# A change to a kernel

A Trainium2 kernel in Tile for eight cores. Each change is traced through the code before it is run; then its result is given, and at the end why.

## The inputs

From the reference program:

~~~python
kernel_name = 'mk_seq_preln_d1_jaxref_r4_509993'
~~~

The reference program's inputs, by name, type and shape, before any split over the cores:

~~~text
L0_attn_x: bfloat16 [4, 1024, 256]
L0_attn_qkv_w: bfloat16 [768, 256]
L0_attn_qkv_b: bfloat16 [768]
L0_attn_proj_w: bfloat16 [256, 256]
L0_attn_proj_b: bfloat16 [256]
L0_ffn_centroids: bfloat16 [8, 256]
L0_ffn_ln_g: bfloat16 [8, 256]
L0_ffn_ln_b: bfloat16 [8, 256]
L0_ffn_w1: bfloat16 [8, 1024, 256]
L0_ffn_b1: bfloat16 [8, 1024]
L0_ffn_w2: bfloat16 [8, 256, 1024]
L0_ffn_b2: bfloat16 [8, 256]
~~~

## The kernel

This version passes the check below. Parts that the changes do not touch are left out, as marked.

~~~python
import contextlib
import numpy as np
import concourse.bass as bass
import concourse.tile as tile
from concourse import mybir
from concourse.kernels.custom_comms.mesh import tile_mesh_allgather_device
from concourse.libnrt import PhysicalAddress, get_dma_mask_from_physical, logical_to_physical_core_id
BF = mybir.dt.bfloat16
F32 = mybir.dt.float32
I16 = mybir.dt.int16
I32 = mybir.dt.int32
ACTF = mybir.ActivationFunctionType
OP = mybir.AluOpType
AX = mybir.AxisListType
P = 128
D = 256
H = 16
S = 1024
Q = 512
E = 8
F = 1024
C = 64
WCOLS = 4360
GROUPS = [list(range(8))]
EPS = 1e-5
SLACK = 0.35
AFILL = 0.5
OVER = 0.5
SAFE = 4 * (70 / 72) ** 2
OVN = C + 0.5
SHARD = ("core_a", "core_b", "hbm")
def input_shard_spec():
    return {
        "L0_attn_x": (("core_a", "core_b"), None, None),
        "L0_ffn_w1": (SHARD, None, None),
        "L0_ffn_w2": (SHARD, None, None),
        "L0_ffn_b1": (SHARD, None),
        "L0_ffn_b2": (SHARD, None),
        "L0_ffn_ln_g": (SHARD, None),
        "L0_ffn_ln_b": (SHARD, None),
    }
def _tables():
    import ml_dtypes
    bf = ml_dtypes.bfloat16
    half = 8
    freqs = 1.0 / 10000.0 ** (np.arange(half, dtype=np.float64) / half)
    pos = np.arange(S, dtype=np.float64)
    ang = pos[:, None] * freqs[None, :]
    row = np.zeros((32, S))
    row[0:8] = np.cos(ang).T
    row[8:16] = np.cos(ang).T
    row[16:24] = np.sin(ang).T
    row[24:32] = np.sin(ang).T
    csk = np.tile(row, (4, 1))
    r = np.arange(P)[:, None]
    c = np.arange(64)[None, :]
    capq = np.stack([
        np.concatenate([np.where(r <= 2 * c + p, 1.0, 0.0), csk[:, p::2], 2.0 * r + p], axis=1) for p in range(2)
    ])
    perm = np.zeros((P, 256))
    for h in range(8):
        for r_ in range(16):
            perm[h * 16 + r_, h * 32 + r_] = 1.0
        for r_ in range(8):
            perm[h * 16 + 8 + r_, h * 32 + 16 + r_] = -1.0
            perm[h * 16 + r_, h * 32 + 24 + r_] = 1.0
    ident = np.eye(P)
    dup = np.zeros((P, P))
    lsel = np.zeros((P, 4))
    for j in range(4):
        lsel[32 * j + 16, j] = 1.0
        for r_ in range(32):
            dup[32 * j + r_ % 16, 32 * j + r_] = 1.0
            dup[32 * j + 16 + r_ % 16, 32 * j + r_] = 1.0
    upper = (np.arange(P)[:, None] < np.arange(P)[None, :]).astype(np.float64)
    row0 = np.zeros((P, P))
    row0[0] = 1.0
    off = np.tile(256.0 * np.arange(E), (P, 2))
    hm = (np.arange(P)[:, None] // 32 == np.arange(16)[None, :] % 4).astype(np.float64)
    ioe = np.tile(8.0 - np.arange(E), (P, 2))
    consta = np.concatenate([ident, perm, dup], axis=1).astype(bf)
    constb = np.concatenate([upper, np.ones((P, P)), row0, lsel, off, ioe, hm], axis=1).astype(bf)
    slots = np.tile((np.arange(E)[:, None] * 256 + np.arange(C)[None, :]).reshape(1, -1), (P, 1)).astype(np.int16)
    return dict(csk=csk.astype(bf), capq=capq.astype(bf), consta=consta, constb=constb, slots=slots)
def kernel(tc: tile.TileContext, ins: dict, outs: list) -> None:
    nc = tc.nc
    out = outs[0]
    T = {k: nc.inline_tensor(v, name="tab_" + k) for k, v in _tables().items()}
    par = nc.sync.snap(nc.sync.partition_id() % 2, min_val=0, max_val=1)
    parq = nc.tensor.snap(nc.tensor.partition_id() % 2, min_val=0, max_val=1)
    x = ins["L0_attn_x"]
    qkv_w = ins["L0_attn_qkv_w"]
    with contextlib.ExitStack() as es:
        cp = es.enter_context(tc.sbuf_pool(name="const", bufs=1))
        wk = es.enter_context(tc.sbuf_pool(name="work", bufs=2))
        pp = es.enter_context(tc.sbuf_pool(name="pexp", bufs=4))
        psS = es.enter_context(tc.psum_pool(name="psS", bufs=2))
        psO = es.enter_context(tc.psum_pool(name="psO", bufs=1))
        psM = es.enter_context(tc.psum_pool(name="psM", bufs=3))
        def sb(shape, dt, name, pool=cp, **kw):
            kw.setdefault("tag", name)
            return pool.tile(shape, dt, name=name, **kw)
        def M(shape=(P, 512), dt=F32):
            return psM.tile(list(shape), dt, name="M")
        warm = sb([P, 1], F32, "warm")
        nc.vector.memset(warm[:], 0.0)
        zero = sb([P, P], BF, "zero")
        nc.vector.memset(zero[:], 0.0)
        mhalf = sb([P, 4], F32, "mhalf")
        nc.vector.memset(mhalf[:], -0.5)
        xk = sb([P, 8, D], BF, "xk")
        xv = x[0].rearrange("(t p) d -> p t d", p=P)
        nc.sync.dma_start(out=xk[:, 0:4, :], in_=xv[:, 0:4, :])
        wq = sb([P, 6, D], BF, "wq")
        wqv = qkv_w.rearrange("(t p) d -> p t d", p=P)
        nc.scalar.dma_start(out=wq[:, 0:4, :], in_=wqv[:, 0:4, :])
        ca = sb([P, 512], BF, "ca")
        nc.sync.dma_start(out=ca[:], in_=T["consta"][:, :])
        ident, perm, dup = ca[:, 0:128], ca[:, 128:384], ca[:, 384:512]
        bq = sb([6, P], BF, "bq")
        nc.sync.dma_start(out=bq[:], in_=ins["L0_attn_qkv_b"].rearrange("(t p) -> t p", p=P))
        w1n = sb([P, 8, D], BF, "w1n")
        nc.scalar.dma_start(out=w1n[:], in_=ins["L0_ffn_w1"][0].rearrange("(t p) d -> p t d", p=P))
        gb = sb([2, D], BF, "gb")
        nc.sync.dma_start(out=gb[0:1, :], in_=ins["L0_ffn_ln_g"][:, :])
        nc.sync.dma_start(out=gb[1:2, :], in_=ins["L0_ffn_ln_b"][:, :])
        b1o = sb([8, P], BF, "b1o")
        nc.sync.dma_start(out=b1o[:], in_=ins["L0_ffn_b1"][0].rearrange("(t p) -> t p", p=P))
        csk = sb([P, S], BF, "csk")
        nc.sync.dma_start(out=csk[:, 0:512], in_=T["csk"][:, 0:512])
        capq = sb([P, 64 + Q + 1], BF, "capq")
        nc.sync.dma_start(out=capq[:], in_=T["capq"][bass.ds(par, 1)].rearrange("o p c -> p (o c)"))
        cap, csq = capq[:, 0:64], capq[:, 64:64 + Q]
        nc.sync.dma_start(out=wq[:, 4:6, :], in_=wqv[:, 4:6, :])
        vb = sb([P, D], BF, "vb")
        nc.sync.dma_start(out=vb[:], in_=ins["L0_attn_qkv_b"][512:768].partition_broadcast(P))
        nc.sync.dma_start(out=xk[:, 4:8, :], in_=xv[:, 4:8, :])
        w2n = sb([P, 2, F], BF, "w2n")
        nc.sync.dma_start(out=w2n[:], in_=ins["L0_ffn_w2"][0].rearrange("(t p) d -> p t d", p=P))
        nc.sync.dma_start(out=csk[:, 512:1024], in_=T["csk"][:, 512:1024])
        b2o = sb([P, D], BF, "b2o")
        nc.sync.dma_start(out=b2o[:], in_=ins["L0_ffn_b2"][0].partition_broadcast(P))
        cb = sb([P, 436], BF, "cb")
        nc.sync.dma_start(out=cb[:], in_=T["constb"][:, :])
        upper, ones, row0 = cb[:, 0:128], cb[:, 128:256], cb[:, 256:384]
        lsel, off, ioe = cb[:, 384:388], cb[:, 388:404], cb[:, 404:420]
        pw = sb([P, 2, D], BF, "pw")
        nc.sync.dma_start(out=pw[:], in_=ins["L0_attn_proj_w"].rearrange("(t p) d -> p t d", p=P))
        cen = sb([E, D], BF, "cen")
        nc.sync.dma_start(out=cen[:], in_=ins["L0_ffn_centroids"][:, :])
        xq = sb([P, 4, D], BF, "xq")
        nc.sync.dma_start(
            out=xq[:].unsqueeze(2),
            in_=x[0].rearrange("(t p two) d -> p t two d", t=4, p=P, two=2)[:, :, bass.ds(par, 1), :],
        )
        pb = sb([P, D], BF, "pb")
# ... lines 157 to 205 left out
        EN = mybir.EngineType
        def keep(n):
            ps = M()
            for _ in range(n):
                nc.tensor.matmul(out=ps[:], lhsT=zero[:, 0:P], rhs=zero[:, 0:1].to_broadcast([P, 512]), start=True, stop=True)
        def A(kind, shape):
            pool = {"S": psS, "O": psO, "M": psM}[kind]
            return pool.tile(list(shape), F32, name=kind)
        def ln_stats(hf):
            for t in range(4 * hf, 4 * hf + 4):
                st = wk.tile([P, 6], F32, name="st")
                nc.vector.bn_stats(out=st[:], in_=xk[:, t, :])
                nc.vector.bn_aggr(out=mv[:, t, :], in_=st[:])
            r = sb([P, 4], F32, "l1_%d" % hf)
            nc.vector.tensor_scalar(out=r[:], in0=mv[:, 4 * hf:4 * hf + 4, 1], scalar1=EPS, scalar2=None, op0=OP.add)
            nc.gpsimd.tensor_tensor(out=r[:], in0=r[:], in1=mhalf[:], op=OP.pow)
            lnr[hf] = r
        lnr = {}
        def ln_xh(hf):
            r = lnr[hf]
            for tt in range(4):
                t = 4 * hf + tt
                nc.vector.tensor_scalar(out=xh[:, t, :], in0=xk[:, t, :], scalar1=mv[:, t, 0:1],
                                        scalar2=r[:, tt:tt + 1], op0=OP.subtract, op1=OP.mult)
        def ln_T(hf, d):
            ps = M((P, 512), BF)
            for tt in range(4):
                nc.tensor.transpose(out=ps[:, tt * P:(tt + 1) * P], in_=xh[:, 4 * hf + tt, d * P:(d + 1) * P],
                                    identity=ident)
            if d == 1 and hf == 0:
                nc.scalar.copy(out=xT[:, d, hf * 512:(hf + 1) * 512], in_=ps[:])
            else:
                nc.vector.tensor_copy(out=xT[:, d, hf * 512:(hf + 1) * 512], in_=ps[:])
        def qkw(qk):
            ps2 = psS.tile([P, 2, 512], F32, name="S")
            for d in range(2):
                for rt in range(2):
                    nc.tensor.matmul(out=ps2[:, d, rt * 256:(rt + 1) * 256],
                                     lhsT=wq[:, 2 * qk + rt, d * P:(d + 1) * P], rhs=perm, start=True, stop=True)
            nc.scalar.copy(out=wT[:, :, qk, :], in_=ps2[:])
        def qkbias():
            ps = M((P, 6), BF)
            nc.tensor.transpose(out=ps[:], in_=bq[:], identity=ident[0:6, 0:6])
            nc.vector.tensor_copy(out=bT[:], in_=ps[:])
            ps = M((P, 8))
            for qk in range(2):
                for g in range(4):
                    nc.tensor.matmul(out=ps[:, qk * 4 + g:qk * 4 + g + 1], lhsT=perm[:, (g % 2) * P:(g % 2 + 1) * P],
                                     rhs=bT[:, 2 * qk + g // 2:2 * qk + g // 2 + 1], start=True, stop=True)
            nc.vector.tensor_copy(out=bias[:].rearrange("p a b -> p (a b)"), in_=ps[:])
        qtmp = {}
        def do_k(hf, g):
            ps = M()
            for d in range(2):
                nc.tensor.matmul(out=ps[:], lhsT=wT[:, d, 1, g * P:(g + 1) * P],
                                 rhs=xT[:, d, hf * 512:(hf + 1) * 512], start=(d == 0), stop=(d == 1))
            nc.vector.scalar_tensor_tensor(out=k32[:, g, hf * 512:(hf + 1) * 512], in0=ps[:],
                                           scalar=bias[:, 1, g:g + 1], in1=csk[:, hf * 512:(hf + 1) * 512],
                                           op0=OP.add, op1=OP.mult)
        def do_q(hf, g):
            ps = M((P, 2, 256))
            for d in range(2):
                nc.tensor.matmul(out=ps[:, 0, :], lhsT=wT[:, d, 0, g * P:(g + 1) * P],
                                 rhs=xT[:, d, hf * 512:(hf + 1) * 512][:, bass.ds(parq, 256, 2)],
                                 start=(d == 0), stop=(d == 1))
            qt = wk.tile([P, 256], BF, name="qt")
            nc.vector.scalar_tensor_tensor(out=qt[:], in0=ps[:, 0, :], scalar=bias[:, 0, g:g + 1],
                                           in1=csq[:, hf * 256:(hf + 1) * 256], op0=OP.add, op1=OP.mult)
            qtmp[hf, g] = (ps, qt)
        def do_qdup(hf, g):
            ps, qt = qtmp.pop((hf, g))
            nc.tensor.matmul(out=ps[:, 1, :], lhsT=dup, rhs=qt[:], start=True, stop=True)
            if hf == 0 and g >= 2:
                nc.scalar.copy(out=q32[:, g, hf * 256:(hf + 1) * 256], in_=ps[:, 1, :])
            else:
                nc.vector.tensor_copy(out=q32[:, g, hf * 256:(hf + 1) * 256], in_=ps[:, 1, :])
            if hf == 1:
                for j in range(4):
                    eng = nc.vector if j < 2 else nc.gpsimd
                    r = slice(32 * j, 32 * j + 32)
                    eng.tensor_copy(out=q32m[g // 2][r, g % 2, j, :], in_=q32[r, g, 256:512])
        def wv():
            ps = M((P, 2, D), BF)
            for d in range(2):
                for rt in range(2):
                    nc.tensor.transpose(out=ps[:, d, rt * P:(rt + 1) * P], in_=wq[:, 4 + rt, d * P:(d + 1) * P],
                                        identity=ident)
            nc.scalar.copy(out=wvT[:], in_=ps[:])
        def do_v(k2):
            ps = M((P, 2, D))
            for i in range(2):
                kt = 2 * k2 + i
                for d in range(2):
                    nc.tensor.matmul(out=ps[:, i, :], lhsT=xT[:, d, kt * P:(kt + 1) * P], rhs=wvT[:, d, :],
                                     start=(d == 0), stop=(d == 1))
            nc.vector.tensor_tensor(out=v32[:, 2 * k2:2 * k2 + 2, :, 0:16],
                                    in0=ps[:].rearrange("p i (h r) -> p i h r", r=16),
                                    in1=vb[:].rearrange("p (h r) -> p h r", r=16).unsqueeze(1).to_broadcast(
                                        [P, 2, H, 16]), op=OP.add)
        def w_small():
            ps = M((P, 12), BF)
            for d in range(2):
                nc.tensor.transpose(out=ps[:, 2 * d:2 * d + 2], in_=gb[:, d * P:(d + 1) * P], identity=ident[0:2, 0:2])
            nc.tensor.transpose(out=ps[:, 4:12], in_=b1o[:], identity=ident[0:8, 0:8])
            nc.vector.tensor_copy(out=gbT[:].rearrange("p a b -> p (a b)"), in_=ps[:, 0:4])
            nc.vector.tensor_copy(out=lnbT[:], in_=ps[:, 0:4].rearrange("p (a b) -> p a b", b=2)[:, :, 1])
            nc.vector.tensor_copy(out=b1T[:], in_=ps[:, 4:12])
        def do_w(i):
            ps = M((P, 8, P), BF)
            pf = ps[:].rearrange("p a b -> p (a b)")
            if i < 2:
                for ft in range(8):
                    nc.tensor.transpose(out=ps[:, ft, :], in_=w1n[:, ft, i * P:(i + 1) * P], identity=ident)
                nc.scalar.copy(out=w1r[:, i, :], in_=pf)
                nc.vector.tensor_scalar(out=mineA[:, i * 1024:(i + 1) * 1024], in0=pf, scalar1=gbT[:, i, 0:1],
                                        scalar2=None, op0=OP.mult)
            else:
                for k in range(8):
                    ft, dt = (i - 2) * 4 + k // 2, k % 2
                    nc.tensor.transpose(out=ps[:, k, :], in_=w2n[:, dt, ft * P:(ft + 1) * P], identity=ident)
                if i == 2:
                    nc.scalar.copy(out=mineB[:, (i - 2) * 1024:(i - 1) * 1024], in_=pf)
                else:
                    nc.scalar.copy(out=mineB[:, (i - 2) * 1024:(i - 1) * 1024], in_=pf)
        def w_bias_a():
            ps = M((P, 8))
            for i in range(16):
                ft, d = i // 2, i % 2
                nc.tensor.matmul(out=ps[:, ft:ft + 1], lhsT=w1r[:, d, ft * P:(ft + 1) * P], rhs=lnbT[:, d:d + 1],
                                 start=(d == 0), stop=(d == 1))
            nc.vector.tensor_tensor(out=b1p[:], in0=ps[:], in1=b1T[:], op=OP.add)
            nc.vector.tensor_scalar(out=mineB[:, 2048:2056], in0=b1p[:], scalar1=-1.0, scalar2=None, op0=OP.mult)
        def w_bias_b():
            ps = M((P, D))
            for ft in range(8):
                nc.tensor.matmul(out=ps[:], lhsT=b1p[:, ft:ft + 1].to_broadcast([P, P]),
                                 rhs=mineB[:, ft * 256:(ft + 1) * 256], start=(ft == 0), stop=(ft == 7))
            nc.vector.tensor_tensor(out=mineB[:, 2056:2312], in0=ps[:], in1=b2o[:], op=OP.add)
        ptiles = {}
        ptiles_used = []
        def widths(hf, m):
            res = []
            o = 0
            for kt in (2 * m + 1, 2 * m):
                c0 = max(0, 64 * kt - 256 * hf)
                res.append((kt, c0, 256 - c0, o))
                o += 256 - c0
            return res, o
        stiles = {}
        def do_s(u):
            with tc.high_priority():
                do_s_(u)
        def do_e(u):
            with tc.high_priority():
                do_e_(u)
        def do_s_(u):
            hf, g, m, pr = u
            res, W = widths(hf, m)
            ps = psS.tile([P, 2, 512], F32, name="S")
            if hf == 0 and u != (0, 0, 0, 0):
                nc.tensor.matmul(out=ps[:, 0, :], lhsT=zero[:, 0:P], rhs=zero[:, 0:1].to_broadcast([P, 512]),
                                 start=True, stop=True)
            for kt, c0, w, o in res:
                for jj in range(2):
                    j = 2 * pr + jj
                    if hf == 1:
                        nc.tensor.matmul(out=ps[:, jj, o:o + w], lhsT=k32[:, g, kt * P:(kt + 1) * P],
                                         rhs=q32m[g // 2][:, g % 2, j, c0:256], start=True, stop=True)
                        continue
                    nc.tensor.matmul(out=ps[:, jj, o:o + w],
                                     lhsT=k32[32 * j:32 * j + 32, g, kt * P:(kt + 1) * P],
                                     rhs=q32[32 * j:32 * j + 32, g, hf * 256 + c0:hf * 256 + 256],
                                     start=True, stop=True)
            stiles[u] = ps
        def do_e_(u):
            hf, g, m, pr = u
            res, W = widths(hf, m)
            ps = stiles.pop(u)
            if 2 * m >= 4 * hf:
                ring = ptd if hf else ptda
                pt = ring[len(ptiles_used) % len(ring)]
                ptiles_used.append(u)
                o = 64
            else:
                pt = pp.tile([P, 2, 512], BF, name="pt")
                o = 0
            nc.scalar.activation(out=pt[:, :, o:o + W], in_=ps[:, :, 0:W], func=ACTF.Exp, scale=asc[:])
            if o:
                w1 = res[0][2]
                v = pt[:, :, 64:64 + 2 * w1].rearrange("p j (b c) -> p j b c", b=2)[:, :, :, 0:64]
                eng = nc.vector if pr == 1 or (hf, g, m) == (1, 3, 3) else nc.gpsimd
                eng.tensor_tensor(out=v, in0=v,
                                  in1=cap.unsqueeze(1).unsqueeze(1).to_broadcast([P, 2, 2, 64]), op=OP.mult)
            ptiles[u] = pt
        otiles = {}
        def do_pv(hf, g, m):
            res, W = widths(hf, m)
            if m == 0:
                otiles[hf, g] = psO.tile([P, 512], F32, name="O")
            ob = otiles[hf, g]
            o_ = ob[:, 0:2 * 4 * 17].rearrange("p (q j r) -> p q j r", q=2, j=4)
            pts = [ptiles.pop((hf, g, m, pr)) for pr in range(2)]
            last = (hf, g, m) == (1, 3, 3)
            for _ in range(2 * last):
                nc.tensor.matmul(out=ob[:], lhsT=zero[:, 0:P], rhs=zero[:, 0:1].to_broadcast([P, 512]), start=False,
                                 stop=False, skip_group_check=True)
            gap = 64 if 2 * m >= 4 * hf else 0
            first = m == 0
            for j in range(4):
                for kt, c0, w, o in res:
                    for qt in range(c0 // P, 2):
                        s = gap + o + P * qt - c0
                        nc.tensor.matmul(out=o_[:, qt, j, :], lhsT=pts[j // 2][:, j % 2, s:s + P],
                                         rhs=v32[:, kt, 4 * g + j, 0:17], start=first, stop=(kt == 4 * hf + 3),
                                         skip_group_check=True)
                        first = False
            for _ in range(3 * last):
                nc.tensor.matmul(out=ob[:, 136:512], lhsT=zero[:, 0:P], rhs=zero[:, 0:1].to_broadcast([P, 376]),
                                 start=False, stop=True, skip_group_check=True)
        def norm_a(hf, g):
            o_ = otiles.pop((hf, g))[:, 0:2 * 4 * 17].rearrange("p (q j r) -> p q j r", q=2, j=4)
            rl = wk.tile([P, 2, 4], F32, name="rl")
            nc.vector.reciprocal(out=rl[:], in_=o_[:, :, :, 16])
            nc.vector.tensor_tensor(
                out=an[:, 2 * hf:2 * hf + 2, g // 2, (g % 2) * 64:(g % 2) * 64 + 64].rearrange(
                    "p q (j r) -> p q j r", r=16),
                in0=o_[:, :, :, 0:16], in1=rl[:].unsqueeze(3).to_broadcast([P, 2, 4, 16]), op=OP.mult)
        def norm_t(hf, c):
            ps = M((P, 2, P), BF)
            for i in range(2):
                nc.tensor.transpose(out=ps[:, i, :], in_=an[:, 2 * hf + i, c, :], identity=ident)
            nc.vector.tensor_copy(out=attnT[:, c, hf * 256:(hf + 1) * 256], in_=ps[:].rearrange("p a b -> p (a b)"))
        chl = sb([E, 2, D], BF, "chl")
        def prep_0():
            sm = sb([E, 1], F32, "sm")
            nc.scalar.activation(out=chl[:, 1, :], in_=cen[:], func=ACTF.Copy, accum_out=sm[:])
            nc.gpsimd.tensor_scalar(out=sm[:], in0=sm[:], scalar1=1.0 / D, scalar2=None, op0=OP.mult)
            cc_ = sb([E, D], F32, "cc_")
            nc.gpsimd.tensor_scalar(out=cc_[:], in0=cen[:], scalar1=sm[:], scalar2=None, op0=OP.subtract)
            nc.gpsimd.tensor_copy(out=chl[:, 0, :], in_=cc_[:])
            nc.gpsimd.tensor_tensor(out=chl[:, 1, :], in0=cc_[:], in1=chl[:, 0, :], op=OP.subtract)
        def prep_T(dt):
            ps = M((P, 2, P), BF)
            for c in range(2):
                nc.tensor.transpose(out=ps[:, c, :], in_=pw[:, dt, c * P:(c + 1) * P], identity=ident)
            nc.vector.tensor_copy(out=projT[:, :, dt * P:(dt + 1) * P], in_=ps[:])
        def prep_c():
            ps = M((P, 36), BF)
            for d in range(2):
                for i in range(2):
                    nc.tensor.transpose(out=ps[:, d * 16 + i * 8:d * 16 + i * 8 + 8],
                                        in_=chl[:, i, d * P:(d + 1) * P], identity=ident[0:8, 0:8])
            nc.tensor.transpose(out=ps[:, 32:34], in_=pbr[:], identity=ident[0:2, 0:2])
            nc.vector.tensor_copy(out=cT[:].rearrange("p a b -> p (a b)"), in_=ps[:, 0:32])
            nc.vector.tensor_copy(out=pbT[:], in_=ps[:, 32:34])
        def prep_cw():
            ps = M((P, 2, 8))
            for g in range(2):
                for i in range(4):
                    dt, hl = i // 2, i % 2
                    nc.tensor.matmul(out=ps[:, g, :], lhsT=pw[:, dt, g * P:(g + 1) * P],
                                     rhs=cT[:, dt, hl * 8:hl * 8 + 8], start=(i == 0), stop=(i == 3))
            nc.vector.tensor_copy(out=projT[:, :, 256:264], in_=ps[:])
            nc.vector.tensor_tensor(out=projT[:, :, 264:272], in0=ps[:], in1=projT[:, :, 256:264], op=OP.subtract)
        def prep_x(d):
            ps = M((P, 4, P), BF)
            for t in range(4):
                nc.tensor.transpose(out=ps[:, t, :], in_=xq[:, t, d * P:(d + 1) * P], identity=ident)
            nc.vector.tensor_copy(out=xqT[:, d, :], in_=ps[:].rearrange("p a b -> p (a b)"))
        x2t = {}
        aft = {}
        def proj_pre(t, exact=False):
            hf, i = t // 2, t % 2
            if i == 0:
                x2t[hf] = A("S" if exact else "M", (P, 2, 256))
                aft[hf] = A("S" if exact else "M", (P, 5, 8))
                nc.tensor.matmul(out=aft[hf][:, 2:4, :], lhsT=ident, rhs=off.rearrange("p (t e) -> p t e", e=8),
                                 start=True, stop=False, skip_group_check=True)
            ps, af = x2t[hf][:, i, :], aft[hf][:, i, :]
            nc.tensor.matmul(out=ps, lhsT=ident, rhs=xq[:, t, :], start=(i == 0), stop=False, skip_group_check=True)
            nc.tensor.matmul(out=ps, lhsT=row0, rhs=pb[:], start=False, stop=False, skip_group_check=True)
            for d in range(2):
                for k in range(2):
                    nc.tensor.matmul(out=af, lhsT=xqT[:, d, t * P:(t + 1) * P], rhs=cT[:, d, 8 * k:8 * k + 8],
                                     start=False, stop=False, skip_group_check=True)
                for k in range(2):
                    nc.tensor.matmul(out=af, lhsT=pbT[:, d:d + 1].to_broadcast([P, P]),
                                     rhs=cT[:, d, 8 * k:8 * k + 8], start=False, stop=False, skip_group_check=True)
        def proj_g(t, g):
            hf, i = t // 2, t % 2
            a = attnT[:, g, t * P:(t + 1) * P]
            for k in range(2):
                nc.tensor.matmul(out=aft[hf][:, i, :], lhsT=a, rhs=projT[:, g, 256 + 8 * k:264 + 8 * k], start=False,
                                 stop=(g == 1), skip_group_check=True)
            nc.tensor.matmul(out=x2t[hf][:, i, :], lhsT=a, rhs=projT[:, g, 0:256], start=False, stop=(g == 1),
                             skip_group_check=True)
        gt = {}
        iv = ioe.rearrange("p (t e) -> p t e", e=8)
        def gate_a(hf):
            ts = [2 * hf, 2 * hf + 1]
            mx = wk.tile([P, 2], F32, name="mx")
            nc.vector.tensor_reduce(out=mx[:], in_=aft[hf][:, 0:2, :], axis=AX.X, op=OP.max)
            sc = wk.tile([P, 2, 8], F32, name="sc")
            for i, t in enumerate(ts):
                nc.vector.scalar_tensor_tensor(out=sc[:, i, :], in0=aft[hf][:, i, :], scalar=mx[:, i:i + 1],
                                               in1=iv[:, i, :], op0=OP.is_ge, op1=OP.mult)
            fi = wk.tile([P, 2], F32, name="fi")
            nc.vector.tensor_reduce(out=fi[:], in_=sc[:], axis=AX.X, op=OP.max)
            o2 = oh[:, 2 * hf:2 * hf + 2, :]
            nc.vector.tensor_tensor(out=o2, in0=iv, in1=fi[:].unsqueeze(2).to_broadcast([P, 2, 8]), op=OP.is_equal)
            gt[hf] = mx
        def gate_s(hf):
            ts = [2 * hf, 2 * hf + 1]
            sts = []
            for t in ts:
                st = wk.tile([P, 6], F32, name="st")
                nc.vector.bn_stats(out=st[:], in_=x2t[hf][:, t % 2, :])
                sts.append(st)
            for t, st in zip(ts, sts):
                nc.vector.bn_aggr(out=mv2[:, t, :], in_=st[:])
            var = mv2[:, 2 * hf:2 * hf + 2, 1]
            rh = wk.tile([P, 4], F32, name="rh")
            nc.vector.tensor_scalar(out=rh[:, 0:2], in0=var, scalar1=1.0 + EPS, scalar2=EPS * EPS, op0=OP.mult,
                                    op1=OP.add)
            nc.vector.tensor_scalar(out=rh[:, 2:4], in0=var, scalar1=EPS, scalar2=None, op0=OP.add)
            nc.gpsimd.tensor_tensor(out=rh[:], in0=rh[:], in1=mhalf[:], op=OP.pow)
            nm = wk.tile([P, 2], F32, name="nm")
            nc.gpsimd.tensor_tensor(out=nm[:], in0=mv2[:, 2 * hf:2 * hf + 2, 0], in1=rh[:, 0:2], op=OP.mult)
            nc.gpsimd.tensor_scalar(out=nm[:], in0=nm[:], scalar1=-1.0, scalar2=None, op0=OP.mult)
            rr = rh[:, 2:4]
            mr = wk.tile([P, 2], F32, name="mr")
            nc.gpsimd.tensor_tensor(out=mr[:], in0=mv2[:, 2 * hf:2 * hf + 2, 0], in1=rr, op=OP.mult)
            r1 = wk.tile([P, 2], F32, name="r1")
            nc.gpsimd.tensor_scalar(out=r1[:], in0=rr, scalar1=1.0, scalar2=None, op0=OP.add)
            th = wk.tile([P, 2], F32, name="th")
            nc.gpsimd.tensor_tensor(out=th[:], in0=gt.pop(hf)[:], in1=rr, op=OP.mult)
            gt["rh", hf] = rh, nm
            gt["base", hf] = r1, mr, th
        def gate_rank(hf):
            o2 = oh[:, 2 * hf:2 * hf + 2, :]
            rk = aft[hf][:, 2:4, :]
            nc.tensor.matmul(out=rk, lhsT=upper, rhs=o2, start=False, stop=False, skip_group_check=True)
            nc.tensor.matmul(out=rk[:, 1, :], lhsT=ones, rhs=oh[:, 2 * hf, :], start=False, stop=True,
                             skip_group_check=True)
            gt["rk", hf] = rk
        def gate_sel(hf):
            ts = [2 * hf, 2 * hf + 1]
            o2 = oh[:, 2 * hf:2 * hf + 2, :]
            rk = gt.pop(("rk", hf))
            p8 = wk.tile([P, 2, 8], F32, name="p8")
            nc.vector.tensor_tensor(out=p8[:], in0=rk, in1=o2, op=OP.mult)
            nc.vector.tensor_reduce(out=pos[:, 2 * hf:2 * hf + 2], in_=p8[:], axis=AX.X, op=OP.add)
            for t in ts:
                nc.vector.tensor_scalar(out=sel[:, t, :], in0=slots[:], scalar1=pos[:, t:t + 1], scalar2=None,
                                        op0=OP.is_equal)
        def gate_hat(hf):
            rh, nm = gt.pop(("rh", hf))
            t = 2 * hf
            nc.vector.tensor_scalar(out=hat[:, t, :], in0=x2t[hf][:, t % 2, :], scalar1=mv2[:, t, 0:1],
                                    scalar2=rh[:, 0:1], op0=OP.subtract, op1=OP.mult)
            nc.scalar.activation(out=hat[:, t + 1, :], in_=x2t[hf][:, 1, :], func=ACTF.Identity,
                                 bias=nm[:, 1:2], scale=rh[:, 1:2])
        def gate_base(hf):
            r1, mr, th = gt.pop(("base", hf))
            for i, t in enumerate((2 * hf, 2 * hf + 1)):
                nc.vector.tensor_scalar(out=base[:, t, :], in0=x2t[hf][:, i, :], scalar1=r1[:, i:i + 1],
                                        scalar2=mr[:, i:i + 1], op0=OP.mult, op1=OP.subtract)
            nc.scalar.activation(out=th[:], in_=th[:], func=ACTF.Tanh, scale=0.5)
            nc.gpsimd.tensor_scalar(out=alpha[:, 2 * hf:2 * hf + 2], in0=th[:], scalar1=0.5, scalar2=0.5, op0=OP.mult,
                                    op1=OP.add)
        def gate_all(hf):
            gate_a(hf)
            gate_s(hf)
            gate_rank(hf)
            gate_sel(hf)
            gate_hat(hf)
            gate_base(hf)
        late = []
        def gather_mm(hf, d, kind="M"):
            ps = A(kind, (P, 512))
            for i in range(2):
                t = 2 * hf + i
                nc.tensor.matmul(out=ps[:], lhsT=hat[:, t, d * P:(d + 1) * P], rhs=sel[:, t, :],
                                 start=(i == 0), stop=(i == 1))
            gt["g", hf, d] = ps
        def gather_ev(hf, d):
            ps = gt.pop(("g", hf, d))
            if d == 1 or ("gather", 0, 0) in late:
                nc.scalar.copy(out=xg[:, hf, d, :], in_=ps[:])
            else:
                nc.vector.tensor_copy(out=xg[:, hf, d, :], in_=ps[:])
        def gather(hf, d):
            gather_mm(hf, d)
            gather_ev(hf, d)
        def mkselT(hf):
            ps = psM.tile([P, 4, 256], BF, name="M")
            for pr in range(4):
                for i in range(2):
                    nc.tensor.transpose(out=ps[:, pr, i * P:(i + 1) * P],
                                        in_=sel[:, 2 * hf + i, pr * P:(pr + 1) * P], identity=ident)
            nc.scalar.copy(out=selT[:, hf], in_=ps[:])
        hts = {}
        def ffn1_mm(hf, e, kind="M"):
            ps = A(kind, (P, 8, C))
            for f in range(8):
                for d in range(2):
                    nc.tensor.matmul(out=ps[:, f, :],
                                     lhsT=everyA[:, e, d * 1024 + f * P:d * 1024 + (f + 1) * P],
                                     rhs=xg[:, hf, d, e * C:(e + 1) * C], start=(d == 0), stop=(d == 1))
            hts[hf, e] = ps
        def ffn1_ev(hf, e):
            ps = hts[hf, e]
            ht = wk.tile([P, 8, C], BF, name="ht", bufs=4)
            nc.vector.tensor_tensor(out=ht[:], in0=ps[:],
                                    in1=everyB[:, e, 2048:2056].unsqueeze(2).to_broadcast([P, 8, C]), op=OP.max)
            hts[hf, e] = ht
        def ffn1(hf, e, kind="M"):
            ffn1_mm(hf, e, kind)
            ffn1_ev(hf, e)
        def ffn2_mm(hf, pr, kind="M"):
            ps = A(kind, (P, D))
            h2 = [hts.pop((hf, 2 * pr + i)) for i in range(2)]
            for f in range(8):
                for i in range(2):
                    nc.tensor.matmul(out=ps[64 * i:64 * i + 64, :], lhsT=h2[i][:, f, :],
                                     rhs=everyB[:, 2 * pr + i, f * 256:(f + 1) * 256],
                                     start=(f == 0), stop=(f == 7), skip_group_check=True)
            gt["y", hf, pr] = ps
        def ffn2_ev(hf, pr):
            ps = gt.pop(("y", hf, pr))
            nc.vector.tensor_tensor(out=ysb[:, hf, pr, :], in0=ps[:], in1=cep[:, pr, :], op=OP.add)
        def ffn2(hf, pr, kind="M"):
            ffn2_mm(hf, pr, kind)
            ffn2_ev(hf, pr)
        def mkcep():
            ev = everyB[:, :, 2056:2312].rearrange("p (r two) d -> p two r d", two=2)
            for i in range(2):
                nc.gpsimd.tensor_copy(out=cep[64 * i:64 * i + 64], in_=ev[64 * i:64 * i + 64, i])
        cps = {}
        def comb_mm(hf, pr):
            if pr == 0:
                cps[hf] = [M((P, D)) for _ in range(2)]
            for i in range(2):
                nc.tensor.matmul(out=cps[hf][i][:], lhsT=selT[:, hf, pr, i * P:(i + 1) * P], rhs=ysb[:, hf, pr, :],
                                 start=(pr == 0), stop=(pr == 3))
        def comb_ev(hf):
            for i in range(2):
                t = 2 * hf + i
                nc.vector.scalar_tensor_tensor(out=fin[:, hf, i * D:(i + 1) * D], in0=cps[hf][i][:],
                                               scalar=alpha[:, t:t + 1], in1=base[:, t, :], op0=OP.mult, op1=OP.add)
        ov = out.rearrange("b (t q two) d -> b q two t d", t=4, q=P, two=2)
        def store(hf, cs):
            for c in cs:
                src = fin[:, hf, :] if c == 0 else allf[:, c, hf, :]
                nc.sync.dma_start(out=ov[c // 2][:, c % 2, 2 * hf:2 * hf + 2, :],
                                  in_=src.rearrange("p (t d) -> p t d", t=2))
# ... lines 662 to 665 left out
        def gram(qk):
# ... lines 667 to 673 left out
            rs = wk.tile([P, 4], F32, name="rs")
            nc.vector.tensor_reduce(out=rs[:], in_=ps[:], axis=AX.X, op=OP.add, apply_absolute_value=True)
            b2 = wk.tile([P, 4], F32, name="b2")
# ... lines 677 to 679 left out
        def gram_flag():
            g16 = wk.tile([P, 2], BF, name="g16")
            nc.vector.tensor_copy(out=g16[:], in_=gr[:])
            ps = M((P, 2, P))
            for qk in range(2):
                nc.tensor.matmul(out=ps[:, qk, :], lhsT=g16[:, qk:qk + 1].to_broadcast([P, P]), rhs=ident, start=True,
                                 stop=True)
            m2 = wk.tile([P, 2], F32, name="m2")
            nc.vector.tensor_reduce(out=m2[:], in_=ps[:], axis=AX.X, op=OP.max)
            nc.vector.tensor_tensor(out=atf[:], in0=m2[:, 0:1], in1=m2[:, 1:2], op=OP.mult)
            nc.vector.tensor_scalar(out=asc[:], in0=atf[:], scalar1=SAFE, scalar2=0.25, op0=OP.is_le, op1=OP.mult)
        def check_mm(hf):
            for i in range(2):
                nc.tensor.matmul(out=aft[hf][0:1, 4, :], lhsT=ones[:, 0:1], rhs=oh[:, 2 * hf + i, :], start=False,
                                 stop=(i == 1), skip_group_check=True)
        def check(hf):
            mn = wk.tile([1, 1], F32, name="mn")
            nc.vector.tensor_reduce(out=mn[:], in_=aft[hf][0:1, 4, :], axis=AX.X, op=OP.max)
            fl = wk.tile([1, 2], I32, name="fl")
            nc.gpsimd.tensor_scalar(out=fl[:, 0:1], in0=asc[0:1, :], scalar1=0.125, scalar2=None, op0=OP.is_lt)
            nc.gpsimd.tensor_scalar(out=fl[:, 1:2], in0=mn[:], scalar1=OVN, scalar2=None, op0=OP.is_gt)
            nc.gpsimd.tensor_tensor(out=fl[:, 1:2], in0=fl[:, 0:1], in1=fl[:, 1:2], op=OP.add)
            flags[hf] = fl
        def exact_attn(hf):
            qlim = wk.tile([P, 2], F32, name="qlim", bufs=1)
# ... lines 705 to 707 left out
            hm = wk.tile([P, 16], F32, name="hm", bufs=1)
# ... lines 709 to 715 left out
            qx = wk.tile([P, P], BF, name="qx", bufs=1)
            vx = wk.tile([P, 8, 32], BF, name="vx", bufs=1)
            sm4 = wk.tile([P, 4], F32, name="sm4", bufs=1)
            with tc.For_i(0, 2) as t:
# ... lines 720 to 724 left out
                with tc.For_i(0, 16) as h:
# ... lines 726 to 729 left out
                    ps = psS.tile([P, 2, 512], F32, name="S")
# ... lines 731 to 741 left out
                    pt_ = psO.tile([P, 8, P], BF, name="O")
# ... lines 743 to 750 left out
                pa = psO.tile([P, 2, P], BF, name="O")
# ... lines 752 to 759 left out
        def exact_ffn(hf):
# ... lines 761 to 764 left out
            ps = psO.tile([P, 2, 256], BF, name="O")
# ... lines 766 to 770 left out
            hx = wk.tile([P, 256], BF, name="hx", bufs=1)
            nb = wk.tile([P, 1], F32, name="nb", bufs=1)
            yx = sb([P, 2, D], F32, "yx", tag="w2n")
            ohf = wk.tile([P, 2], F32, name="ohf", bufs=1)
# ... lines 775 to 778 left out
                    def ev(o, w, src=everyB):
                        return src[:, bass.ds(e, 1), bass.ds(o, w)].rearrange("p a b -> p (a b)")
# ... lines 781 to 800 left out
        def guard(hf):
            fl = flags.pop(hf)
            ENG = [EN.PE, EN.Activation, EN.DVE, EN.Pool, EN.SP]
            va = nc.values_load(fl[0:1, 1:2], engines=ENG, skip_runtime_bounds_check_because="only compared")
            with tc.If(va > 0):
                vs = nc.values_load(fl[0:1, 0:1], engines=ENG, skip_runtime_bounds_check_because="only compared")
                with tc.If(vs > 0):
                    exact_attn(hf)
                exact_ffn(hf)
# ... lines 810 to 812 left out
        LAT = dict(gate_a=1.2, gate_rank=.3, gate_hat=3.2, gate_sel=1.8, gate_s=0., check_mm=0., ln_xh=2.5, na=1.2,
# ... lines 814 to 816 left out
        def add(cost, fn, *a, tag=None, deps=()):
            fq.append((cost, fn, a, tag or (fn.__name__,) + a, tuple(deps)))
        def ready_at(q):
            return max([0.] + [done.get(d, 1e9) + LAT.get(d[0], 1.2) for d in q[4]])
        def run1(i=0):
            q = fq[i]
            for d in q[4]:
                assert d in done, (q[3], d)
            tp[0] = max(tp[0], ready_at(q) if q[0] else 0.) + q[0]
            fq.pop(i)
            print('EMIT', round(tp[0],2), q[3]); q[1](*q[2])
            done[q[3]] = max(tp[0], ready_at(q))
        def pump(limit):
            while True:
                for i, q in enumerate(fq):
                    if q[0] and ready_at(q) > tp[0] + .1:
                        continue
                    if any(d not in done for d in q[4]) or (q[0] and tp[0] + OVER * q[0] > limit):
                        continue
                    run1(i)
                    break
                else:
                    return
        def need(tag):
            if tag in done:
                return
            i = [q[3] for q in fq].index(tag)
            for d in fq[i][4]:
                need(d)
            run1([q[3] for q in fq].index(tag))
# ... lines 847 to 882 left out
            ln_stats(1)
            prep_0()
        pend = []
        if True:
            def gathA():
                inc = cc.remote_dma_broadcast_einops(everyA[:], mineA[:], remote_sem=cc.sems[2],
                                                     repeat="R p f -> S p R f")
                cc.wait_inc(cc.sems[2], inc, acquire=[everyA[:]])
            def gathB():
                inc = cc.remote_dma_broadcast_einops(everyB[:], mineB[:], remote_sem=cc.sems[3],
                                                     repeat="R p f -> S p R f")
                cc.wait_inc(cc.sems[3], inc, acquire=[everyB[:]])
            def q_zero():
                q32m.append(sb([P, 2, 4, 256], BF, "q32n", tag="w2n"))
                for i in range(8):
                    nc.gpsimd.memset(q32m[1][:, i // 4, i % 4, :], 0.0)
            def qk(hf, g, deps=()):
                add(.27, do_q, hf, g, deps=deps)
                add(.53, do_k, hf, g, deps=deps)
                add(.13, do_qdup, hf, g, tag=("qk", hf, g), deps=[("do_q", hf, g), ("do_k", hf, g)])
            add(.55, do_w, 1)
            qk(0, 2)
            add(.0, gathA)
            add(.55, do_w, 2)
            qk(0, 3)
            add(0., ln_xh, 1)
            add(.55, do_w, 3)
            add(.27, w_bias_a)
            add(.27, ln_T, 1, 0)
            add(.27, ln_T, 1, 1)
            qk(1, 0)
            add(.9, w_bias_b)
            add(.0, gathB)
            add(.0, q_zero)
            add(.55, do_v, 2)
            add(.55, do_v, 3, tag="vB")
            def flush(auto=False):
                while pend:
                    hf, g, m = pend.pop(0)
                    do_pv(hf, g, m)
                    tp[0] += (8 if m % 2 and (hf == 0 or m == 3) else 16 if hf else 12) * .025 + .03
                    if m == (1 if hf == 0 else 3):
                        norm_a(hf, g)
                        done["na", hf, g] = tp[0]
                        if hf == 1 and g == 1:
                            fq.insert(0, (.14, norm_t, (1, 0), ("norm_t", 1, 0), (("na", 1, 1),)))
            b = 0.
            for n, u in enumerate(units[:16]):
                print('UNIT', n, u, round(tp[0],2), round(ta[0],2)); do_e(u)
                v = units[n + 2]
                if v[2] == 0 and v[3] == 0 and v[:2] != (0, 0):
                    tag = ("qk",) + v[:2]
                    while tag not in done:
                        run1()
                do_s(v)
                if u[3] == 1:
                    if pend:
                        q = pend[1:]
                        del pend[1:]
                        flush()
                        pend += q
                    pend.append(u[:3])
                b = AFILL
                while fq and b > 0:
                    b -= fq[0][0]
                    run1()
            while fq:
                run1()
        with tc.manual_schedule(engines={EN.PE}):
            tp[0] = ta[0] = 0.
            done = {k: 0. for k in done}
            xt = []
            qk(1, 1, xt)
            add(.14, norm_t, 0, 0, deps=[("na", 0, 1)])
            qk(1, 2, xt + [("q_zero",)])
            add(.14, prep_T, 0)
            add(.14, prep_T, 1)
            add(.2, prep_c)
            add(.27, prep_x, 0)
            add(.27, prep_x, 1)
            add(.14, norm_t, 0, 1, deps=[("na", 0, 3)])
            add(.25, prep_cw, deps=[("prep_c",)])
            qk(1, 3, xt + [("q_zero",)])
            pre = [("qk", 1, 2), ("qk", 1, 3), ("prep_x", 0), ("prep_x", 1), ("prep_c",)]
            pj = [("prep_cw",), ("prep_T", 0), ("prep_T", 1)]
            add(.4, proj_pre, 0, deps=pre)
            add(.4, proj_pre, 1, deps=[("proj_pre", 0)])
            for g in range(2):
                for t in range(2):
                    add(.18, proj_g, t, g, deps=[("proj_pre", 1), ("norm_t", 0, g)] + pj)
            pd = [("proj_g", 0, 1), ("proj_g", 1, 1)]
            add(.0, gate_a, 0, deps=pd)
            add(.0, gate_s, 0, deps=pd + [("gate_a", 0)])
            add(.1, gate_rank, 0, deps=[("gate_a", 0)])
            add(.0, gate_sel, 0, deps=[("gate_rank", 0)])
            add(.02, check_mm, 0, deps=[("gate_rank", 0)])
            add(.0, check, 0, deps=[("check_mm", 0)])
            add(.0, gate_hat, 0, deps=[("gate_s", 0), ("gate_rank", 0)])
            add(.0, gate_base, 0, deps=[("gate_hat", 0)])
            for d in range(2):
                add(.53, gather, 0, d, deps=[("gate_hat", 0), ("gate_sel", 0)])
            add(.55, mkselT, 0, deps=[("gate_sel", 0)])
            sdone = {16: 0., 17: .3}
            eend = {}
            def e_cost(n):
                return 2 * widths(units[n][0], units[n][2])[1] / 1200. + .14
            for n, u in list(enumerate(units))[16:]:
                print('UNIT', n, u, round(tp[0],2), round(ta[0],2)); do_e(u)
                eend[n] = max(ta[0], sdone[n] + .2) + e_cost(n)
                ta[0] = eend[n]
                if n + 4 < len(units):
                    v = units[n + 4]
                    if v[2] == 0 and v[3] == 0 and v[:2] != (0, 0) and v[:2] != (0, 1):
                        need(("qk",) + v[:2])
                if n + 2 < len(units):
                    v = units[n + 2]
                    do_s(v)
                    w = widths(v[0], v[2])[1]
                    tp[0] = max(tp[0], eend[n] + .1) + (2 * w * .00052 if v[0] else w * .00052 + .35)
                    sdone[n + 2] = tp[0]
                if u[3] == 0:
                    flush()
                else:
                    pend.append(u[:3])
                if n + 1 < len(units):
                    pump(max(ta[0], sdone[n + 1] + .2) + e_cost(n + 1) + SLACK)
            late = [q[3] for q in fq]
            while fq and fq[0][1] not in (gather, mkselT):
                run1()
            fq = []
            for t in (2, 3):
                proj_pre(t)
            flush()
            for t in (2, 3):
                proj_g(t, 0)
            for d in range(2):
                if ("gather", 0, d) in late:
                    gather_mm(0, d, "S")
        with tc.manual_schedule(engines={EN.PE, EN.Activation, EN.DVE, EN.Pool}):
            for d in range(2):
                if ("gather", 0, d) in late:
                    gather_ev(0, d)
            norm_t(1, 1)
            if ("mkselT", 0) in late:
                mkselT(0)
            guard(0)
            for t in (2, 3):
                proj_g(t, 1)
            ffn1_mm(0, 0, "S")
            gate_a(1)
            ffn1_mm(0, 1, "S")
            gate_rank(1)
            check_mm(1)
            ffn1_mm(0, 2, "M")
            gate_s(1)
            ffn1_mm(0, 3, "O")
            gate_sel(1)
            mkcep()
            ffn1_ev(0, 0)
            gate_hat(1)
            ffn1_mm(0, 4, "S")
            ffn1_ev(0, 2)
            gather_mm(1, 0, "M")
            ffn1_ev(0, 3)
            gather_mm(1, 1, "O")
            gather_ev(1, 0)
            gather_ev(1, 1)
            ffn1_ev(0, 1)
            ffn1_mm(0, 5, "S")
            ffn2_mm(0, 0, "O")
            check(1)
            ffn1_ev(0, 4)
            ffn1_mm(0, 6, "S")
            ffn1_ev(0, 5)
            ffn2_ev(0, 0)
            ffn2_mm(0, 1, "O")
            ffn1_mm(0, 7, "S")
            ffn1_ev(0, 6)
            ffn2_ev(0, 1)
            ffn1_mm(1, 0, "M")
            ffn1_ev(0, 7)
            ffn2_mm(0, 2, "O")
            ffn1_mm(1, 1, "S")
            gate_base(1)
            mkselT(1)
            ffn1_ev(1, 0)
            ffn2_ev(0, 2)
            ffn2_mm(0, 3, "O")
            ffn1_mm(1, 2, "S")
            ffn1_ev(1, 1)
            ffn2_ev(0, 3)
            ffn1_ev(1, 2)
            ffn1_mm(1, 3, "S")
            for pr in range(4):
                comb_mm(0, pr)
            ffn1_ev(1, 3)
            comb_ev(0)
            ffn2_mm(1, 0, "O")
            ffn2_ev(1, 0)
            ks = {4: "S", 5: "S", 6: "M", 7: "S"}
            for pr in range(1, 4):
                if pr < 3:
                    for e in (2 * pr + 2, 2 * pr + 3):
                        ffn1(1, e, ks[e])
                ffn2_mm(1, pr, "O")
                comb_mm(1, pr - 1)
                ffn2_ev(1, pr)
            comb_mm(1, 3)
            comb_ev(1)
            guard(1)
        for hf in range(2):
            for arm in tc.SwitchCoreId([EN.Pool, EN.SP], n=128):
                rank = arm.logical % 8
                if rank == 0:
                    store(hf, [0])
                    n = 0
                    for r in range(1, 8):
                        src = logical_to_physical_core_id(arm.logical + r)
                        n += get_dma_mask_from_physical(src, arm.pa.phys).bit_count()
                    cc.wait_inc(cc.sems[hf], n, acquire=[allf[:, :, hf, :]])
                    store(hf, range(1, 8))
                else:
                    dst = logical_to_physical_core_id(arm.logical - rank)
                    pa = PhysicalAddress.from_phys(dst)
                    cc.remote_dma(allf[:, rank, hf, :], fin[:, hf, :], remote_sem=cc.sems[hf], pid=pa.pnc,
                                  routing_id=pa.rid, dma_engine_mask=get_dma_mask_from_physical(arm.pa.phys, dst))
~~~

## The check

Each version is built for the chip and then run in the instruction-level simulator with its race detector on. The run must end, and the outputs must be finite and agree with the reference within bounds. A version can fail by a data race, a semaphore race, a deadlock, NaN or inf, wrong values, a read of memory that it has not written, or a refusal by the build. The simulator fills memory that was never written with NaN and refuses most reads of bytes that still belong to an earlier tile. Tile gives a tile its slot at its first write; tiles of one tag take their slots in the order in which the code first writes them, while other ready work may be reordered; a deadlock over slots is found when the kernel is built.

## Change 1, to the kernel above

~~~diff
--- before.py
+++ after.py
@@ -23,7 +23,7 @@
 WCOLS = 4360
 GROUPS = [list(range(8))]
 EPS = 1e-5
-SLACK = 0.35
+SLACK = 0.7
 AFILL = 0.5
 OVER = 0.5
 SAFE = 4 * (70 / 72) ** 2
@@ -406,7 +406,7 @@
             o_ = ob[:, 0:2 * 4 * 17].rearrange("p (q j r) -> p q j r", q=2, j=4)
             pts = [ptiles.pop((hf, g, m, pr)) for pr in range(2)]
             last = (hf, g, m) == (1, 3, 3)
-            for _ in range(2 * last):
+            for _ in range((hf, g) == (1, 3) and m > 0):
                 nc.tensor.matmul(out=ob[:], lhsT=zero[:, 0:P], rhs=zero[:, 0:1].to_broadcast([P, 512]), start=False,
                                  stop=False, skip_group_check=True)
             gap = 64 if 2 * m >= 4 * hf else 0
@@ -1010,9 +1010,9 @@
             while fq and fq[0][1] not in (gather, mkselT):
                 run1()
             fq = []
+            flush()
             for t in (2, 3):
                 proj_pre(t)
-            flush()
             for t in (2, 3):
                 proj_g(t, 0)
             for d in range(2):
@@ -1034,50 +1034,52 @@
             gate_rank(1)
             check_mm(1)
             ffn1_mm(0, 2, "M")
+            ffn1_mm(0, 3, "O")
             gate_s(1)
-            ffn1_mm(0, 3, "O")
+            ffn1_ev(0, 0)
+            ffn1_ev(0, 1)
             gate_sel(1)
             mkcep()
-            ffn1_ev(0, 0)
-            gate_hat(1)
+            ffn2_mm(0, 0, "S")
             ffn1_mm(0, 4, "S")
             ffn1_ev(0, 2)
+            gate_hat(1)
+            ffn1_ev(0, 3)
             gather_mm(1, 0, "M")
-            ffn1_ev(0, 3)
             gather_mm(1, 1, "O")
             gather_ev(1, 0)
             gather_ev(1, 1)
-            ffn1_ev(0, 1)
+            ffn2_ev(0, 0)
+            ffn1_ev(0, 4)
             ffn1_mm(0, 5, "S")
-            ffn2_mm(0, 0, "O")
+            ffn1_mm(0, 6, "S")
             check(1)
-            ffn1_ev(0, 4)
-            ffn1_mm(0, 6, "S")
+            ffn2_mm(0, 1, "O")
             ffn1_ev(0, 5)
-            ffn2_ev(0, 0)
-            ffn2_mm(0, 1, "O")
             ffn1_mm(0, 7, "S")
+            ffn2_ev(0, 1)
             ffn1_ev(0, 6)
-            ffn2_ev(0, 1)
-            ffn1_mm(1, 0, "M")
+            ffn2_mm(0, 2, "O")
+            ffn1_mm(1, 0, "S")
             ffn1_ev(0, 7)
-            ffn2_mm(0, 2, "O")
+            gate_base(1)
+            ffn2_ev(0, 2)
+            ffn2_mm(0, 3, "O")
             ffn1_mm(1, 1, "S")
-            gate_base(1)
             mkselT(1)
             ffn1_ev(1, 0)
-            ffn2_ev(0, 2)
-            ffn2_mm(0, 3, "O")
             ffn1_mm(1, 2, "S")
+            ffn2_ev(0, 3)
             ffn1_ev(1, 1)
-            ffn2_ev(0, 3)
+            ffn1_mm(1, 3, "S")
+            comb_mm(0, 0)
+            comb_mm(0, 1)
+            comb_mm(0, 2)
+            comb_mm(0, 3)
             ffn1_ev(1, 2)
-            ffn1_mm(1, 3, "S")
-            for pr in range(4):
-                comb_mm(0, pr)
-            ffn1_ev(1, 3)
             comb_ev(0)
             ffn2_mm(1, 0, "O")
+            ffn1_ev(1, 3)
             ffn2_ev(1, 0)
             ks = {4: "S", 5: "S", 6: "M", 7: "S"}
             for pr in range(1, 4):
~~~

### Trace

1. The hunks in order.
 - `SLACK` 0.35 to 0.7: shifts where `pump` places queued work among the attention units (tags M, S, O).
 - `do_pv`: the zero matmuls move from two at (1,3,3) to one at each of (1,3,1), (1,3,2), (1,3,3); tag O bank.
 - `flush()` moves ahead of `proj_pre(2)` and `proj_pre(3)`: tags O and M.
 - Tail list: reordered; `ffn2_mm(0, 0)` moves from O to S, `ffn1_mm(1, 0)` from M to S, the comb loop is written out. Tags S, O, M and `ht`.

2. Slots. psS has 2 slots of 4 KiB (two banks each), psO one bank, psM three: 4+1+3 = 8 banks, unchanged. `[P, D]` F32 in S is 1 KiB and fits a slot. No SBUF tile is added.

3. SLACK: can an earlier emission violate a dependency? `pump` skips any item with `d not in done`, and `run1` asserts the same. `gate_*`, `check`, `gather` and `mkselT` keep their deps, so emission remains a topological order. `need` looks a tag up only when it is not done, and then it is still in `fq`. Dependencies hold.

4. SLACK: can M slots run out in PE order? `do_q` keeps its M tile until `do_qdup`, and `do_k` needs another. Three open `do_q` tiles would block the next M writer ahead of the freeing `do_qdup`. With the default latency of 1.2 (the LAT entries are partly left out), from tp = 0: do_q(1,1) ends .27, do_k .80, its qdup is ready near 2.0; norm_t .94, do_q(1,2) 1.21, do_k 1.74, prep_T 1.88 and 2.02. At that point `pump` restarts from the list head and takes qdup(1,1), so two are open and the third slot rotates. A tight limit could admit a .27 do_q but refuse a .53 do_k; that window is .13 wide, and the larger limit does not widen it. Can `proj_pre(0)` then take two slots too many? Its deps require ("qk",1,2) and ("qk",1,3), so those tiles are closed. Afterwards x2t[0] and aft[0] hold two, and every other item uses one at a time. The LAT entries are partly left out, so a small doubt stays over the exact trip times, but nothing printed yields three open.

5. Partly emitted late work. If `pump` runs gather(0,0) but not (0,1), `late` holds only the second; `gather_mm` and `gather_ev` test each d separately, and `mkselT` is tested too. While `late` is still `[]`, `gather` with d = 0 evicts on DVE and writes `xg[:, 0, 0]`. Either way each xg half is written once before `ffn1_mm(0, 0)`.

6. The zero matmuls. `range((hf, g) == (1, 3) and m > 0)` takes a bool, giving 0 or 1. Could they damage partial sums? At m = 0 widths give kt 1 and 0 with c0 = 0, so qt 0 and 1 and j 0..3 are all written: columns 0:136. The first carries `start=True`, which the Trainium skill says clears the bits of the whole bank over the written quadrants; all 128 partitions are written. After m = 0 those 136 columns have bits set, and 136:512 have them clear. At m = 1 the filler adds 0 to 0:136 and overwrites 136:512 with 0. At m = 2 and m = 3 it adds 0 everywhere. The `m > 0` term excludes the trip where it would precede the `start`. `last` is still defined for the trailing `range(3 * last)`. Values are unchanged, and `norm_a` reads only 0:136 after m = 3.

7. The moved flush. It runs the remaining `do_pv` and then `norm_a(1, 3)`. Does it need anything from `proj_pre`? It reads `ptiles`, `v32`, `zero` and the O tile, and nothing that `proj_pre` writes. `fq` is already `[]`, and the insertion into it happens only for g == 1. `proj_pre(2)` takes M for x2t[1] and aft[1]; the releases of x2t[0] and aft[0] (`gate_base(0)`, `check(0)`) precede `gather` in `fq` and are emitted by the loop above. `proj_g(t, 0)` still follows both. Order is sound.

8. Tail, S slots, in emission order.
 - ffn1(0,0) and ffn1(0,1) take both; ev(0,0) and ev(0,1) now come before the next S writer.
 - ffn2_mm(0,0) reuses the first and ffn1(0,4) the second. Are its operands bf16 `ht` tiles rather than the PSUM tiles `hts` held earlier? Both evs precede it, so `hts[hf, e] = ht` is in force.
 - ffn2_ev(0,0) and ev(0,4) precede ffn1(0,5) and ffn1(0,6).
 - ev(0,5) precedes ffn1(0,7); ev(0,6) precedes ffn1(1,0); ev(0,7) precedes ffn1(1,1).
 - ev(1,0) precedes ffn1(1,2); ev(1,1) precedes ffn1(1,3).
 - In the loop, ffn1(1,4) follows ev(1,2), and ffn1(1,5) follows ev(1,3).
 Never more than two live; no cycle.

9. O slot: ffn1(0,3), ev(0,3), gather(1,1), gather_ev(1,1), ffn2(0,1), its ev, ffn2(0,2), its ev, ffn2(0,3), its ev, ffn2(1,0), its ev. Each release precedes the next write.

10. M slots: x2t[1] and aft[1] hold two. ffn1(0,2) takes the third, freed by ev(0,2) before gather(1,0), freed by gather_ev(1,0). `check(1)` releases aft[1], `gate_base(1)` releases x2t[1], both before `mkselT(1)`. `comb_mm(0, 0)` then needs two of three; available. `comb_ev(0)` frees them before `comb_mm(1, 0)`; ffn1(1,6) takes the third.

11. `ht`, four slots. ev(0,4) is the fifth tile and needs ht(0,0), last read by ffn2_mm(0,0), earlier. ev(0,5) needs ht(0,1), same reader. ev(0,6) and ev(0,7) follow ffn2_mm(0,1). ev(1,0) and ev(1,1) follow ffn2_mm(0,2); ev(1,2) and ev(1,3) follow ffn2_mm(0,3). ffn1_ev(1,4) and (1,5) follow ffn2_mm(1,0). No wait points forward.

12. Data moves. `gather_mm(1, 0)` needs `hat` and `sel`: `gate_hat(1)` and `gate_sel(1)` are ahead. `ffn2_ev(0, 0)` needs `cep`: `mkcep` is ahead. `comb_mm(0, 3)` reads ysb(0,3), written by `ffn2_ev(0, 3)` ahead. `ffn2_mm(1, 0)` needs ev(1,0) and ev(1,1), ahead; ev(1,3) may follow it, since only ffn2_mm(1,1) uses it. `gate_base(1)` precedes `comb_ev(1)`. `gate_hat(1)` waits on Pool's `rh`, issued in `gate_s(1)` before `mkcep`, so no Pool inversion.

13. ffn2_mm in S interleaves two `start` groups on partitions 0:64 and 64:128 of one bank. Does one clear the other? The Trainium skill makes groups in different quadrants independent, and these use quadrants 0-1 and 2-3.

14. `exact_attn`, `exact_ffn` and `gram` are partly left out; `guard` calls keep their places, with the S and O tiles ahead of them all consumed. No fault was found. The riskiest new access is `ffn2_mm(0, 0, "S")`, closed by `ffn1_ev(0, 0)` and `ffn1_ev(0, 1)` ahead of it; the remaining doubt is the SLACK-driven order. The forecast is a pass.

Verdict before the run: it passes the check (chance of passing: 87 in 100).

### Result

The version passed the check.

## Why change 1 passed

A near version read memory that it had not written, or went out of bounds:

~~~text
concourse.bass_interp.WorkerFailure: Worker process crashed during simulation: 1 (exit code 1), 2 (exit code 1), 3 (exit code 1), 4 (exit code 1), 5 (exit code 1), 6 (exit code 1), 7 (exit code 1), 8 (exit code 1)
Worker 1 raised RuntimeError: Attempt to read data for psum tensor O_1423 (id: 107) accessed memory that's potentially conflicting with
- O_1264 (line 404, id: 94)
(The other workers' errors are in this exception's `raised`, and on stderr.)
~~~

From that version to this one:

~~~diff
--- before.py
+++ after.py
@@ -407,5 +407,5 @@
             pts = [ptiles.pop((hf, g, m, pr)) for pr in range(2)]
             last = (hf, g, m) == (1, 3, 3)
-            for _ in range(1 * ((hf, g) == (1, 3))):
+            for _ in range((hf, g) == (1, 3) and m > 0):
                 nc.tensor.matmul(out=ob[:], lhsT=zero[:, 0:P], rhs=zero[:, 0:1].to_broadcast([P, 512]), start=False,
                                  stop=False, skip_group_check=True)
~~~

The place most likely to break is the filler matmul in `do_pv`, which carries `start=False`. At m = 0 `do_pv` has just taken a new tile with `psO.tile`, and the filler stands before the j loop whose first matmul carries `start=first`. `(hf, g) == (1, 3) and m > 0` gives no trip there, so the start matmul is the tile's first write. At m = 1, 2, 3 the filler finds 0:136 written since that start and adds zero. The start cleared the bits of 136:512, so the m = 1 filler overwrites them.

The near version lacks only `and m > 0`. At (1, 3, 0) its filler becomes the first access to the new O tile. The message says a read for `O_1423` touched memory potentially conflicting with `O_1264`; the message names no group, but the differing line adds an access to the tile of (1, 3) only, so that is the new tile.

The deciding rule, that the simulator refuses most reads of bytes that still belong to an earlier tile, is the check's, and the message shows such a refusal. That a matmul without the start flag adds where the bit is set comes from the PSUM skill page. On a chip the near version's early filler would likely be harmless (not run): the start matmul clears the bits, 0:136 is overwritten, and the printed `norm_a` reads nothing else.

The trace in hindsight. The forecast was right, and step 6 decided it: "The `m > 0` term excludes the trip where it would precede the `start`" names the line that separates the two versions. Step 4 has two false figures. "from tp = 0": before the first `pump` the loop runs `tp[0] = max(tp[0], eend[n] + .1)` plus a term for `do_s`, and `eend[16]` is at least .34, so every time listed there, "norm_t .94" included, is too early. "that window is .13 wide": `do_q` moves tp by .27 first, so limits from tp + .135 to tp + .535 admit it and refuse `do_k`, a width of .40. Step 4 also left a doubt because LAT lines are omitted; the pass settles its M-slot doubt for this build. The slot and `ht` counts of steps 8 to 11 hold on recount.

To carry over. When a filler matmul with `start=False` is moved to other trips of an accumulation loop, check that on every trip it follows the start matmul of the same tile, above all on the trip that takes the new tile.
